# A change to a kernel

A Trainium2 kernel in raw Bass. Each change is traced through the code before it is run; then its result is given, and at the end why.

## The inputs

From the reference program:

~~~python
kernel_name = 'mk_macaron_d1_jaxref_r8_33ab12'
_drawn_inputs = setup_inputs
def setup_inputs(seed: int=0):
    np.random.seed(seed)
    _w = jnp.asarray
    def _L0_attn_setup():
        import jax, jax.numpy as jnp
        import numpy as np
        B, N, D = (4, 512, 128)
        EPS = 1e-05
        key = jax.random.key(seed)
        kx, kq, kk, kv, ka, kg, ko = jax.random.split(key, 7)
        s = D ** (-0.5)
        return {'x': jax.random.normal(kx, (B, N, D), dtype=jnp.float32), 'gamma': jnp.ones((D,), dtype=jnp.float32), 'wq': jax.random.normal(kq, (D, D), dtype=jnp.float32) * s, 'wk': jax.random.normal(kk, (D, D), dtype=jnp.float32) * s, 'wv': jax.random.normal(kv, (D, D), dtype=jnp.float32) * s, 'wa': jax.random.normal(ka, (D, 2 * D), dtype=jnp.float32) * s, 'wg': jax.random.normal(kg, (D, D), dtype=jnp.float32) * s, 'wo': jax.random.normal(ko, (D, D), dtype=jnp.float32) * s}
    _L0_attn_in = _L0_attn_setup()
    def _L0_ffn_setup():
        import jax, jax.numpy as jnp
        import numpy as np
        BLOCK = 16
        _GRID = jnp.array([0.0, 0.5, 1.0, 1.5, 2.0, 3.0, 4.0, 6.0], dtype=jnp.float32)
        _MID = jnp.array([0.25, 0.75, 1.25, 1.75, 2.5, 3.5, 5.0], dtype=jnp.float32)
        def fp4_quant_dequant(x):
            shape = x.shape
            xb = x.reshape(shape[:-1] + (shape[-1] // BLOCK, BLOCK))
            scale = jnp.max(jnp.abs(xb), axis=-1, keepdims=True) / 6.0
            scale = jnp.maximum(scale, jnp.float32(1e-12))
            xn = xb / scale
            idx = jnp.searchsorted(_MID, jnp.abs(xn))
            q = _GRID[idx] * jnp.sign(xn) * scale
            return q.reshape(shape)
        def fp4_linear(x, w):
            xq = fp4_quant_dequant(x)
            wq = fp4_quant_dequant(w)
            return jnp.einsum('bsk,nk->bsn', xq, wq)
        key = jax.random.key(seed)
        k1, k2, k3, k4 = jax.random.split(key, 4)
        H, I = (128, 352)
        x = jax.random.normal(k1, (4, 512, H), dtype=jnp.float32)
        w_gate = jax.random.normal(k2, (I, H), dtype=jnp.float32) * 0.02
        w_up = jax.random.normal(k3, (I, H), dtype=jnp.float32) * 0.02
        w_down = jax.random.normal(k4, (H, I), dtype=jnp.float32) * 0.02
        return {'x': x, 'w_gate': w_gate, 'w_up': w_up, 'w_down': w_down}
    _L0_ffn_in = _L0_ffn_setup()
    _d = {'L0_attn_x': _L0_attn_in['x'], 'L0_attn_gamma': _L0_attn_in['gamma'], 'L0_attn_wq': _L0_attn_in['wq'], 'L0_attn_wk': _L0_attn_in['wk'], 'L0_attn_wv': _L0_attn_in['wv'], 'L0_attn_wa': _L0_attn_in['wa'], 'L0_attn_wg': _L0_attn_in['wg'], 'L0_attn_wo': _L0_attn_in['wo'], 'L0_ffn_w_gate': _L0_ffn_in['w_gate'], 'L0_ffn_w_up': _L0_ffn_in['w_up'], 'L0_ffn_w_down': _L0_ffn_in['w_down']}
    _x0 = _d['L0_attn_x']
    _d['L0_attn_x'] = jax.random.normal(jax.random.fold_in(jax.random.key(seed), 1), (8, 256, 128), dtype=_x0.dtype)
    del _x0
    return _d
def setup_inputs(seed=0):
    import zlib
    import numpy as np
    out = dict(_drawn_inputs(seed))
    spreads = {'L0_attn_gamma': (1.0, 0.2)}
    factors = {'L0_ffn_w_gate': 4.936, 'L0_ffn_w_up': 4.626, 'L0_ffn_w_down': 4.722}
    for name, (base, spread) in spreads.items():
        noise = np.random.default_rng([zlib.crc32(name.encode()), seed]).standard_normal(out[name].shape)
        drawn = base * np.exp(spread * noise) if base else spread * noise
        out[name] = jnp.asarray(drawn.astype(out[name].dtype))
    for name, factor in factors.items():
        out[name] = (out[name] * factor).astype(out[name].dtype)
    return out
~~~

## The kernel

This version passes the check below. Parts that the changes do not touch are left out, as marked.

~~~python
from contextlib import ExitStack
import concourse.bass as bass
import numpy as np
from concourse import mybir
ALU = mybir.AluOpType
ACT = mybir.ActivationFunctionType
AX = mybir.AxisListType
F32 = mybir.dt.float32
BF16 = mybir.dt.bfloat16
P = 128
BANK = 512
BLOCK = 16
EPS = 1e-5
SIXTH = float(np.float32(1.0 / 6.0))
SCALE_MIN = 1e-12
TIE_DOWN = 1.0 + 2.0 ** -22
SQUARE_SCALE = float(2.0 ** 11 / np.sqrt(6.0))
MAGIC = float(2 ** 15 * round(4.0 / 3.0 * 2 ** 22 / 2 ** 15))
TO_INTEGER = float(1.5 * 2 ** 23)
TINY = 1e-18
def wait(eng, sem, value):
    if isinstance(value, int) and value <= 0:
        return
    eng.wait_ge(sem, value)
def macaron(nc, x, gamma, wq, wk, wv, wa, wg, wo, w_gate, w_up, w_down, out):
    B, N, D = x.shape
    I = w_gate.shape[0]
    assert D == P and N == 2 * P
    TILES = B * N // P
    PAIRS = TILES // 2
    XB = 2 * D // BLOCK
    HB = 2 * I // BLOCK
    PD = 2 * D
    PI = 2 * I
    CH = [(c, min(P, I - c)) for c in range(0, I, P)]
    NCH = len(CH)
    GU_COLS = 2 * NCH * D
    W_COLS = GU_COLS + I
    REST = CH[-1][1]
    LOADS = 4
    TL = TILES // LOADS
    CHUNK = BANK
    CHUNKS = B * N // CHUNK
    SEQS = CHUNK // N
    CHUNK_TILES = CHUNK // P
    x_v = x.rearrange("b (s p) d -> p (b s) d", p=P)
    out_v = out.rearrange("b (s p) d -> p (b s) d", p=P)
    with ExitStack() as ctx:
        def sb(name, shape, dt=F32):
            return ctx.enter_context(nc.sbuf_tensor(name, shape, dt))
        def sem(name):
            return ctx.enter_context(nc.semaphore(name))
        psum = ctx.enter_context(nc.psum_tensor("psum", [P, 8, BANK], F32))
        x_tok = sb("x_tok", [P, TILES, D])
# ... lines 55 to 64 left out
        w_sq = sb("w_sq", [P, W_COLS], BF16)
        w_round = sb("w_round", [P, W_COLS])
# ... lines 67 to 77 left out
        mean = sb("mean", [P, TILES])
        mean_var = sb("mean_var", [P, TILES, 2])
        norm_sq = sb("norm_sq", [P, TILES])
        norm_scale = sb("norm_scale", [P, TILES])
        x_norm = sb("x_norm", [P, 2, PD])
        x_amax = sb("x_amax", [P, 2, XB])
        x_nscale = sb("x_nscale", [P, 2, XB])
        x_inv = sb("x_inv", [P, 2, XB])
        x_val = sb("x_val", [P, 2, PD])
        x_sq = sb("x_sq", [P, 2, PD], BF16)
        x_round = sb("x_round", [P, 2, PD])
        x_fp4 = sb("x_fp4", [P, 2, PD])
        x_T = sb("x_T", [P, 2, PD])
        silu = sb("silu", [P, 2, 2, I])
        hid = sb("hid", [P, 2, PI])
        h_amax = sb("h_amax", [P, 2, HB])
        h_nscale = sb("h_nscale", [P, 2, HB])
        h_inv = sb("h_inv", [P, 2, HB])
        h_val = sb("h_val", [P, 2, PI])
        h_sq = sb("h_sq", [P, 2, PI], BF16)
        h_round = sb("h_round", [P, 2, PI])
        h_fp4 = sb("h_fp4", [P, 2, PI])
        h_T = sb("h_T", [P, 2, 2, NCH, P])
        L = B * N
# ... lines 102 to 120 left out
        GATE, UP, XT, HT, DOWN = 0, 2, 4, 5, 7
        A_RI, A_QK, A_VG, A_XT = 0, 2, 5, 4
        A_OUT = 0
# ... lines 124 to 141 left out
        w_amaxed = sem("w_amaxed")
        w_scaled = sem("w_scaled")
        w_inverse = sem("w_inverse")
        w_valued = sem("w_valued")
        w_squared = sem("w_squared")
        w_added = sem("w_added")
        w_rounded = sem("w_rounded")
# ... lines 149 to 154 left out
        pair_stated = [sem(f"pair_stated{t}") for t in range(2)]
        pair_varied = [sem(f"pair_varied{t}") for t in range(2)]
        norm_squared = sem("norm_squared")
        norm_ready = sem("norm_ready")
        x_normed = sem("x_normed")
        x_amaxed = sem("x_amaxed")
        x_scaled = sem("x_scaled")
        x_inverse = sem("x_inverse")
        x_valued = sem("x_valued")
        x_squared = sem("x_squared")
        x_added = sem("x_added")
        x_rounded = sem("x_rounded")
        x_fp4ed = sem("x_fp4ed")
        x_turned = sem("x_turned")
# ... lines 169 to 172 left out
        h_amaxed = sem("h_amaxed")
        h_scaled = sem("h_scaled")
        h_inverse = sem("h_inverse")
        h_valued = sem("h_valued")
        h_squared = sem("h_squared")
        h_added = sem("h_added")
        h_rounded = sem("h_rounded")
        h_fp4ed = sem("h_fp4ed")
        h_turned = sem("h_turned")
        h_T_ready = sem("h_T_ready")
        down_ready = sem("down_ready")
# ... lines 184 to 222 left out
        attn_added = sem("attn_added")
        def wait_apart(eng, sem, value):
            eng.wait_ge(consts, 1)
            eng.wait_ge(sem, value)
        def blocks(ap, n):
            return ap.rearrange("p (b k) -> p b k", k=BLOCK)
        def spread(ap, n):
            return ap.unsqueeze(2).to_broadcast([P, n, BLOCK])
        block = ctx.enter_context(nc.Block())
        @block.sync
        def _(sp):
            for n in range(LOADS):
                sp.dma_start(x_tok[:, n * TL:(n + 1) * TL, :], x_v[:, n * TL:(n + 1) * TL, :]).then_inc(x_in[n], 16)
            sp.dma_start(gamma_col[:, :], gamma.rearrange("(p o) -> p o", o=1)).then_inc(gamma_in, 16)
            for n, w in enumerate((wq, wk, wv, wg)):
                sp.dma_start(proj_raw[:, 2 + n, :], w).then_inc(proj_in, 16)
            sp.dma_start(proj_raw[:, 0:2, :], wa.rearrange("k (c n) -> k c n", c=2)).then_inc(proj_in, 16)
            sp.dma_start(wo_sb[:, :], wo).then_inc(proj_in, 16)
            with sp.Fori(0, PAIRS) as i:
                sp.wait_ge(ffn_added, PAIRS + 3 + i)
                sp.dma_start(out_v[:, bass.ds(2 * i, 2), :], x_tok[:, bass.ds(2 * i, 2), :]).then_inc(out_done, 16)
            sp.wait_ge(out_done, 16 * PAIRS)
        @block.tensor
        def _(pe):
            def turn_x(i, slot):
                pe.wait_ge(x_fp4ed, i + 1)
                wait(pe, x_T_ready, i)
                for t in range(2):
                    mm = nc.tensor.transpose(psum[:, XT, t * P:(t + 1) * P],
                                             x_fp4[:, slot, t * D:(t + 1) * D], ident[:, :])
                mm.then_inc(x_turned, 1)
            def gate_up_mm(i, slot):
                pe.wait_ge(x_T_ready, i + 1)
                wait(pe, hid_ready, i)
                for t in range(2):
                    nc.tensor.matmul(psum[:, GATE + t, 0:I], x_T[:, slot, t * P:(t + 1) * P], gate_T[:, :],
                                     start=True, stop=True)
                    mm = nc.tensor.matmul(psum[:, UP + t, 0:I], x_T[:, slot, t * P:(t + 1) * P], up_T[:, :],
                                          start=True, stop=True)
                mm.then_inc(gate_up, 1)
            def turn_h(i, slot):
                pe.wait_ge(h_fp4ed, i + 1)
                pe.wait_ge(h_T_ready, i + 1)
                for t in range(2):
                    for c, (at, n) in enumerate(CH):
                        mm = nc.tensor.transpose(psum[0:n, HT + t, c * P:(c + 1) * P],
                                                 h_fp4[:, slot, t * I + at:t * I + at + n], ident[:, :])
                mm.then_inc(h_turned, 1)
            def down_mm(i, slot):
                pe.wait_ge(h_T_ready, i + 2)
                pe.wait_ge(ffn_added, i + 2)
                for t in range(2):
                    for c, (at, n) in enumerate(CH):
                        mm = nc.tensor.matmul(psum[:, DOWN, t * D:(t + 1) * D],
                                              h_T[0:n, slot, t, c, :], down_T[0:n, c, :],
                                              start=(c == 0), stop=(c == NCH - 1))
                mm.then_inc(down_ready, 1)
            def ffn(first):
                def step(i, slot):
                    turn_h(i - 1, 1 - slot)
                    turn_x(i + 1, 1 - slot)
                    gate_up_mm(i + 1, 1 - slot)
                    down_mm(i - 1, 1 - slot)
                turn_x(first, 0)
                if first == 0:
                    pe.wait_ge(w_ready, 2)
                gate_up_mm(first, 0)
                turn_x(first + 1, 1)
                if first == 0:
                    turn_down_weights()
                gate_up_mm(first + 1, 1)
                if first == 0:
                    pe.wait_ge(w_ready, 4)
                    pe.wait_ge(ht_pad, 1)
                step(first + 1, 1)
                with pe.Fori((first + 2) // 2, (first + PAIRS - 2) // 2) as j:
                    for s in range(2):
                        step(2 * j + s, s)
                step(first + PAIRS - 2, 0)
                for s in range(2):
                    turn_h(first + PAIRS - 2 + s, s)
                    down_mm(first + PAIRS - 2 + s, s)
            def turn_down_weights():
                pe.wait_ge(w_fp4ed, 2)
                for c, (at, n) in enumerate(CH):
                    mm = nc.tensor.transpose(psum[0:n, DOWN, c * P:(c + 1) * P],
                                             w_raw[:, GU_COLS + at:GU_COLS + at + n], ident[:, :])
                mm.then_inc(w_turned, 1)
# ... lines 311 to 318 left out
            def turn_a(i, slot):
                pe.wait_ge(a_normed, 2 * i + 2)
                wait(pe, a_T_ready, i)
                for t in range(2):
                    mm = nc.tensor.transpose(psum[:, A_XT, t * P:(t + 1) * P],
                                             a_norm[:, slot, t * D:(t + 1) * D], ident[:, :])
                mm.then_inc(a_turned, 1)
# ... lines 326 to 363 left out
        def _(act):
            def square_weights(n, a, b):
                act.wait_ge(w_valued, n)
                nc.scalar.activation(w_sq[:, a:b], w_raw[:, a:b], ACT.Square, scale=SQUARE_SCALE).then_inc(w_squared, 1)
            def down_weights():
                square_weights(2, GU_COLS, W_COLS)
                act.wait_ge(w_turned, 3)
                nc.scalar.copy(down_T[:, 0:NCH - 1, :], psum[:, DOWN, 0:(NCH - 1) * P].rearrange("p (c n) -> p c n", n=D)
                               ).then_inc(w_ready, 1)
                nc.scalar.copy(down_T[0:REST, NCH - 1, :], psum[0:REST, DOWN, (NCH - 1) * P:NCH * P]).then_inc(w_ready, 1)
            def square_x(i, slot):
                act.wait_ge(x_valued, i + 1)
                nc.scalar.activation(x_sq[:, slot, :], x_val[:, slot, :], ACT.Square,
                                     scale=SQUARE_SCALE).then_inc(x_squared, 1)
            def copy_x(i, slot):
                act.wait_ge(x_turned, i + 1)
                wait(act, gate_up, i - 1)
                nc.scalar.copy(x_T[:, slot, :], xT_ps).then_inc(x_T_ready, 1)
            def silu_gate(i, slot):
                act.wait_ge(gate_up, i + 1)
                nc.scalar.activation(silu[:, slot, :, :], gate_ps, ACT.Silu).then_inc(silu_ready, 1)
            def square_h(i, slot):
                act.wait_ge(h_valued, i + 1)
                nc.scalar.activation(h_sq[:, slot, :], h_val[:, slot, :], ACT.Square,
                                     scale=SQUARE_SCALE).then_inc(h_squared, 1)
            def copy_h(i, slot):
                act.wait_ge(h_turned, i + 3)
                act.wait_ge(down_ready, i + 1)
                nc.scalar.copy(h_T[:, slot, :, :, :].rearrange("p t c k -> p t (c k)"), hT_ps).then_inc(h_T_ready, 1)
            def ffn(first):
                def step(i, slot):
                    copy_h(i - 1, 1 - slot)
                    copy_x(i + 1, 1 - slot)
                    square_h(i, slot)
                    square_x(i + 2, slot)
                    silu_gate(i + 1, 1 - slot)
                square_x(first, 0)
                copy_x(first, 0)
                square_x(first + 1, 1)
                copy_x(first + 1, 1)
                silu_gate(first, 0)
                if first == 0:
                    down_weights()
                square_h(first, 0)
                square_x(first + 2, 0)
                silu_gate(first + 1, 1)
                step(first + 1, 1)
                with act.Fori((first + 2) // 2, (first + PAIRS - 2) // 2) as j:
                    for s in range(2):
                        step(2 * j + s, s)
                last = first + PAIRS - 2
                copy_h(last - 1, 1)
                copy_x(last + 1, 1)
                square_h(last, 0)
                silu_gate(last + 1, 1)
                copy_h(last, 0)
                square_h(last + 1, 1)
                copy_h(last + 1, 1)
            act.dma_start(w_raw[:, 0:(NCH - 1) * D].rearrange("p (c k) -> p c k", k=D),
                          w_gate[0:(NCH - 1) * P, :].rearrange("(c p) k -> p c k", p=P)).then_inc(w_in, 16)
            act.dma_start(w_raw[0:REST, (NCH - 1) * D:NCH * D], w_gate[(NCH - 1) * P:I, :]).then_inc(w_in, 16)
# ... lines 425 to 436 left out
            def copy_a(i, slot):
                act.wait_ge(a_turned, i + 1)
                wait(act, projected, i - 1)
                nc.scalar.copy(a_T[:, slot, :], psum[:, A_XT, 0:PD]).then_inc(a_T_ready, 1)
            def take(i, slot):
                act.wait_ge(projected, i + 1)
                wait(act, kv_ready, i - 1)
                wait(act, q_gate_ready, i - 1)
                wait(act, radius2_ready, i - 1)
                nc.scalar.copy(qk[:, slot, :, :].rearrange("p h n -> p (h n)"), psum[:, A_QK + slot, :]).then_inc(qk_copied, 1)
                nc.scalar.activation(a_sq[:, slot, :, :].rearrange("p h n -> p (h n)"), psum[:, A_RI + slot, :],
                                     ACT.Square).then_inc(a_squared, 1)
                nc.scalar.activation(gate[:, slot, :], psum[:, A_VG + slot, N:2 * N], ACT.Silu).then_inc(gate_ready, 1)
# ... lines 450 to 479 left out
            for c in range(CHUNKS):
# ... lines 481 to 485 left out
                nc.scalar.activation(cosine[:, at], cosine[:, at], ACT.Sin, scale=float(-2 * np.pi),
                                     bias=half_pi[:, 0:1]).then_inc(cos_ready, 1)
            ffn(PAIRS)
        @block.gpsimd
        def _(pool):
            def layer_norm_scale(first, n, done, count):
                at = slice(first, first + n)
                pool.wait_ge(varied, done)
                nc.gpsimd.tensor_scalar(norm_sq[:, at], mean_var[:, at, 1], EPS, None, ALU.add).then_inc(norm_squared, 1)
                nc.gpsimd.tensor_copy(mean[:, at], mean_var[:, at, 0]).then_inc(norm_ready, 1)
                pool.wait_ge(norm_squared, count)
                nc.gpsimd.tensor_tensor(norm_scale[:, at], norm_sq[:, at], minus_half[:, 0:n], ALU.pow).then_inc(norm_ready, 1)
            def value_x(i, slot):
                pool.wait_ge(x_inverse, i + 1)
                nc.gpsimd.tensor_tensor(blocks(x_val[:, slot, :], XB), blocks(x_norm[:, slot, :], XB),
                                        spread(x_inv[:, slot, :], XB), ALU.mult).then_inc(x_valued, 1)
            def value_h(i, slot):
                pool.wait_ge(h_inverse, i + 1)
                nc.gpsimd.tensor_tensor(blocks(h_val[:, slot, :], HB), blocks(hid[:, slot, :], HB),
                                        spread(h_inv[:, slot, :], HB), ALU.mult).then_inc(h_valued, 1)
            def fp4_h(i, slot):
                pool.wait_ge(h_rounded, i + 1)
                pool.wait_ge(h_turned, i + 1)
                nc.gpsimd.tensor_tensor(blocks(h_fp4[:, slot, :], HB), blocks(h_round[:, slot, :], HB),
                                        spread(h_nscale[:, slot, :], HB), ALU.mult).then_inc(h_fp4ed, 1)
            def attn_norm_scale(i, slot, varied):
                at = bass.ds(2 * i, 2)
                wait_apart(pool, pair_varied[0], varied)
                wait_apart(pool, pair_varied[1], varied)
                nc.gpsimd.tensor_scalar(pair_sq[:, slot, :], pair_mean_var[:, slot, :, 1], D + EPS, EPS * EPS,
                                        ALU.mult, ALU.add).then_inc(norm_squared, 1)
                nc.gpsimd.tensor_copy(mean[:, at], pair_mean_var[:, slot, :, 0]).then_inc(norm_ready, 1)
                pool.wait_ge(norm_squared, i + 2)
                nc.gpsimd.tensor_tensor(norm_scale[:, at], pair_sq[:, slot, :], minus_half[:, 0:2], ALU.pow
                                        ).then_inc(norm_ready, 1)
            def ffn(first):
                value_x(first, 0)
                value_x(first + 1, 1)
                for s in range(2):
                    value_h(first + s, s)
                    value_x(first + s + 2, s)
                    fp4_h(first + s, s)
                with pool.Fori((first + 2) // 2, (first + PAIRS - 2) // 2) as j:
                    i = 2 * j
                    for s in range(2):
                        value_h(i + s, s)
                        value_x(i + s + 2, s)
                        if first == 0:
                            attn_norm_scale(i + s - 2, s, i + s + 1)
                        fp4_h(i + s, s)
                for s in range(2):
                    value_h(first + PAIRS - 2 + s, s)
                    if first == 0:
                        attn_norm_scale(PAIRS - 4 + s, s, PAIRS - 1 + s)
                    fp4_h(first + PAIRS - 2 + s, s)
                if first == 0:
                    for s in range(2):
                        attn_norm_scale(PAIRS - 2 + s, s, PAIRS + 1 + s)
            nc.gpsimd.memset(warm[:, :], 0.0).then_inc(warm_zero, 1)
            nc.gpsimd.memset(ident[:, :], 0.0).then_inc(ident_zero, 1)
            nc.gpsimd.memset(minus_half[:, :], -0.5).then_inc(consts, 1)
            nc.gpsimd.memset(half_pi[:, :], float(np.pi / 2)).then_inc(consts, 1)
            nc.gpsimd.memset(tiny[:, :], TINY).then_inc(consts, 1)
            nc.gpsimd.memset(zeros[:, :], 0.0).then_inc(consts, 1)
            pool.wait_ge(ident_zero, 1)
            nc.gpsimd.affine_select(out=ident[:, :], in_=ident[:, :], compare_op=ALU.not_equal, fill=1.0,
                                    base=0, pattern=[[-1, P]], channel_multiplier=1).then_inc(ident_ready, 1)
            pool.wait_ge(consts, 1)
            layer_norm_scale(0, TILES, TILES, 1)
            pool.wait_ge(gamma_in, 16)
# ... lines 556 to 581 left out
            def turn_kv(c):
                at = bass.ds(c * CHUNK, CHUNK)
                pool.wait_ge(sin_ready, c + 1)
                nc.gpsimd.tensor_tensor(y_half[:, at], kv[:, at], sine[:, at], ALU.mult).then_inc(kv_turned, 1)
                pool.wait_ge(cos_ready, c + 1)
                nc.gpsimd.tensor_tensor(denom[:, at], kv[:, at], cosine[:, at], ALU.mult).then_inc(kv_turned, 1)
            def sine_back(c):
                at = bass.ds(c * CHUNK, CHUNK)
                pool.wait_ge(scanned, 2 * c + 1)
                nc.gpsimd.tensor_tensor(y_half[:, at], sine[:, at], tangent[:, at], ALU.mult).then_inc(sin_back, 1)
# ... lines 592 to 600 left out
        def _(dve):
# ... lines 602 to 611 left out
            nc.vector.memset(w_raw[REST:P, (2 * NCH - 1) * D:2 * NCH * D], 0.0).then_inc(w_pad, 1)
            def tile_stats(t, t_slot, out, done):
                nc.vector.bn_stats(stats[:, t_slot, :], x_tok[:, bass.ds(t, 1), :].rearrange("p a b -> p (a b)")
                                   ).then_inc(stated, 1)
                dve.wait_ge(stated, done)
                nc.vector.bn_aggr(out, stats[:, t_slot, :]).then_inc(varied, 1)
            def normed(out, t):
                at = bass.ds(t, 1)
                return nc.vector.tensor_scalar(out, x_tok[:, at, :].rearrange("p a b -> p (a b)"),
                                               mean[:, at], norm_scale[:, at], ALU.subtract, ALU.mult)
            def scales(amax, nscale, inv, amaxed, scaled, inverse, done):
                dve.wait_ge(amaxed, done)
                nc.vector.tensor_scalar(nscale, amax, -SIXTH, -SCALE_MIN, ALU.mult, ALU.min).then_inc(scaled, 1)
                nc.vector.tensor_scalar(inv, amax, SIXTH * TIE_DOWN, SCALE_MIN * TIE_DOWN, ALU.mult, ALU.max
                                        ).then_inc(scaled, 1)
                dve.wait_ge(scaled, 2 * done)
                nc.vector.reciprocal(inv, inv).then_inc(inverse, 1)
            def scales_x(i, slot):
                dve.wait_ge(x_normed, 2 * i + 2)
                nc.vector.tensor_reduce(x_amax[:, slot, :], blocks(x_norm[:, slot, :], XB), AX.X, ALU.max,
                                        apply_absolute_value=True).then_inc(x_amaxed, 1)
                scales(x_amax[:, slot, :], x_nscale[:, slot, :], x_inv[:, slot, :], x_amaxed, x_scaled, x_inverse, i + 1)
            def rounding(out, sq, val, squared, added, rounded, done):
                dve.wait_ge(squared, done)
                nc.vector.scalar_tensor_tensor(out=out, in0=sq, scalar=MAGIC, in1=val, op0=ALU.add, op1=ALU.add
                                               ).then_inc(added, 1)
                dve.wait_ge(added, done)
                nc.vector.scalar_tensor_tensor(out=out, in0=sq, scalar=MAGIC, in1=out, op0=ALU.add, op1=ALU.subtract
                                               ).then_inc(rounded, 1)
            def round_x(i, slot):
                rounding(x_round[:, slot, :], x_sq[:, slot, :], x_val[:, slot, :], x_squared, x_added, x_rounded, i + 1)
                dve.wait_ge(x_rounded, i + 1)
                wait(dve, x_turned, i - 1)
                nc.vector.tensor_tensor(blocks(x_fp4[:, slot, :], XB), blocks(x_round[:, slot, :], XB),
                                        spread(x_nscale[:, slot, :], XB), ALU.mult).then_inc(x_fp4ed, 1)
            def hidden(i, slot):
                dve.wait_ge(silu_ready, i + 1)
                nc.vector.tensor_tensor(hid[:, slot, :].rearrange("p (t n) -> p t n", t=2), silu[:, slot, :, :], up_ps,
                                        ALU.mult).then_inc(hid_ready, 1)
                dve.wait_ge(hid_ready, i + 1)
                nc.vector.tensor_reduce(h_amax[:, slot, :], blocks(hid[:, slot, :], HB), AX.X, ALU.max,
                                        apply_absolute_value=True).then_inc(h_amaxed, 1)
            def scales_h(i, slot):
                scales(h_amax[:, slot, :], h_nscale[:, slot, :], h_inv[:, slot, :], h_amaxed, h_scaled, h_inverse, i + 1)
            def round_h(i, slot):
                rounding(h_round[:, slot, :], h_sq[:, slot, :], h_val[:, slot, :], h_squared, h_added, h_rounded, i + 1)
            def ffn(first):
                def enter(k, slot, norms):
                    dve.wait_ge(norm_ready, 2 * norms)
                    for t in range(2):
                        normed(x_norm[:, slot, t * D:(t + 1) * D], 2 * k + t).then_inc(x_normed, 1)
                    scales_x(first + k, slot)
                def leave(k, slot):
                    at = x_tok[:, bass.ds(2 * k, 2), :]
                    dve.wait_ge(down_ready, first + k + 3)
                    nc.vector.scalar_tensor_tensor(out=at, in0=down_ps.rearrange("p (t d) -> p t d", t=2),
                                                   scalar=0.5, in1=at, op0=ALU.mult, op1=ALU.add).then_inc(ffn_added, 1)
                def attn_stats(k, slot):
                    wait_apart(dve, ffn_added, k + 3)
                    for t in range(2):
                        nc.vector.bn_stats(stats[:, t, :], x_tok[:, bass.ds(2 * k + t, 1), :].rearrange("p a b -> p (a b)")
                                           ).then_inc(pair_stated[t], 1)
                    for t in range(2):
                        wait_apart(dve, pair_stated[t], k + 3)
                        nc.vector.bn_aggr(pair_mean_var[:, slot, t, :], stats[:, t, :]).then_inc(pair_varied[t], 1)
                def step(k, slot, norms=0, ahead=True, behind=2):
                    hidden(first + k, slot)
                    scales_h(first + k, slot)
                    if ahead:
                        enter(k + 2, slot, norms)
                    if behind > 1 and first == 0:
                        attn_stats(k - 2, slot)
                    round_h(first + k, slot)
                    if ahead:
                        round_x(first + k + 2, slot)
                    if behind > 0:
                        leave(k - 1, 1 - slot)
                base = 1 if first == 0 else PAIRS + 2
                per = 0 if first == 0 else 1
                enter(0, 0, base)
                enter(1, 1, base)
                round_x(first, 0)
                round_x(first + 1, 1)
                if first == 0:
                    weights_down()
                for s in range(2):
                    step(s, s, base + per, behind=s)
                with dve.Fori(1, PAIRS // 2 - 1) as j:
                    for s in range(2):
                        step(2 * j + s, s, base + per * (j + 1))
                for s in range(2):
                    step(PAIRS - 2 + s, s, ahead=False)
                if first == 0:
                    attn_stats(PAIRS - 2, 0)
                leave(PAIRS - 1, 1)
                if first == 0:
                    attn_stats(PAIRS - 1, 1)
            def weights(n, a, b):
                ba, bb = a // BLOCK, b // BLOCK
                w, amax, nscale, inv = w_raw[:, a:b], w_amax[:, ba:bb], w_nscale[:, ba:bb], w_inv[:, ba:bb]
                nc.vector.tensor_reduce(amax, blocks(w, bb - ba), AX.X, ALU.max, apply_absolute_value=True
                                        ).then_inc(w_amaxed, 1)
                scales(amax, nscale, inv, w_amaxed, w_scaled, w_inverse, n)
                dve.wait_ge(w_inverse, n)
                nc.vector.tensor_tensor(blocks(w, bb - ba), blocks(w, bb - ba), spread(inv, bb - ba), ALU.mult
                                        ).then_inc(w_valued, 1)
                rounding(w_round[:, a:b], w_sq[:, a:b], w, w_squared, w_added, w_rounded, n)
                dve.wait_ge(w_rounded, n)
                nc.vector.tensor_tensor(blocks(w, bb - ba), blocks(w_round[:, a:b], bb - ba), spread(nscale, bb - ba),
                                        ALU.mult).then_inc(w_fp4ed, 1)
            def weights_down():
                dve.wait_ge(wd_in, 16)
                weights(2, GU_COLS, W_COLS)
# ... lines 725 to 732 left out
            def norm_a(i, slot, first):
                dve.wait_ge(norm_ready, 2 * i + 4)
                if not first:
                    dve.wait_ge(a_turned, i - 1)
                for t in range(2):
                    normed(a_norm[:, slot, t * D:(t + 1) * D], 2 * i + t).then_inc(a_normed, 1)
# ... lines 739 to 827 left out
_INS = ["L0_attn_x", "L0_attn_gamma", "L0_attn_wq", "L0_attn_wk", "L0_attn_wv", "L0_attn_wa", "L0_attn_wg", "L0_attn_wo",
        "L0_ffn_w_gate", "L0_ffn_w_up", "L0_ffn_w_down"]
_OUTS = [((8, 256, 128), "float32")]
def kernel(**inputs):
# ... lines 832 to 837 left out
    for name in _INS:
        a = _np.ascontiguousarray(inputs[name])
        arrays[f"in_{name}_dram"] = a
        args.append(nc.dram_tensor(f"in_{name}_dram", a.shape, _mybir.dt.from_np(a.dtype), kind="ExternalInput").ap())
    for i, (shape, dtype) in enumerate(_OUTS):
        dt = _mybir.dt.from_np(_np.dtype(dtype))
        args.append(nc.dram_tensor(f"out_{i}_dram", shape, dt, kind="ExternalOutput").ap())
# ... lines 845 to 848 left out
~~~

## The check

Each version is built for the chip and then run in the instruction-level simulator with its race detector on. The run must end, and the outputs must be finite and agree with the reference within bounds. A version can fail by a data race, a semaphore race, a deadlock, NaN or inf, wrong values, a read of memory that it has not written, or a refusal by the build. The simulator fills memory that was never written with NaN and refuses most reads of bytes that still belong to an earlier tile.

## Change 1, to the kernel above

~~~diff
--- before.py
+++ after.py
@@ -78,6 +78,7 @@
         mean = sb("mean", [P, TILES])
         mean_var = sb("mean_var", [P, TILES, 2])
         norm_sq = sb("norm_sq", [P, TILES])
+        norm_shift = sb("norm_shift", [P, TILES])
         norm_scale = sb("norm_scale", [P, TILES])
         x_norm = sb("x_norm", [P, 2, PD])
         x_amax = sb("x_amax", [P, 2, XB])
@@ -155,6 +156,7 @@
         pair_stated = [sem(f"pair_stated{t}") for t in range(2)]
         pair_varied = [sem(f"pair_varied{t}") for t in range(2)]
         norm_squared = sem("norm_squared")
+        mean_turned = sem("mean_turned")
         norm_ready = sem("norm_ready")
         x_normed = sem("x_normed")
         x_amaxed = sem("x_amaxed")
@@ -224,6 +226,16 @@
         def wait_apart(eng, sem, value):
             eng.wait_ge(consts, 1)
             eng.wait_ge(sem, value)
+        def there(k):
+            return not isinstance(k, int) or 0 <= k < PAIRS
+        def steps(eng, first, step):
+            for k in range(2):
+                step(first + k, k, k)
+            with eng.Fori((first + 2) // 2, (first + PAIRS - 2) // 2) as j:
+                for s in range(2):
+                    step(2 * j + s, 2 * j + (s - first), s)
+            for k in range(PAIRS - 2, PAIRS + 2):
+                step(first + k, k, k % 2)
         def blocks(ap, n):
             return ap.rearrange("p (b k) -> p b k", k=BLOCK)
         def spread(ap, n):
@@ -278,30 +290,23 @@
                                               start=(c == 0), stop=(c == NCH - 1))
                 mm.then_inc(down_ready, 1)
             def ffn(first):
-                def step(i, slot):
-                    turn_h(i - 1, 1 - slot)
-                    turn_x(i + 1, 1 - slot)
-                    gate_up_mm(i + 1, 1 - slot)
-                    down_mm(i - 1, 1 - slot)
+                def step(i, k, slot):
+                    if there(k - 2):
+                        turn_h(i - 2, slot)
+                    if there(k + 1):
+                        turn_x(i + 1, 1 - slot)
+                        gate_up_mm(i + 1, 1 - slot)
+                    if there(k - 2):
+                        down_mm(i - 2, slot)
                 turn_x(first, 0)
                 if first == 0:
                     pe.wait_ge(w_ready, 2)
                 gate_up_mm(first, 0)
-                turn_x(first + 1, 1)
                 if first == 0:
                     turn_down_weights()
-                gate_up_mm(first + 1, 1)
-                if first == 0:
                     pe.wait_ge(w_ready, 4)
                     pe.wait_ge(ht_pad, 1)
-                step(first + 1, 1)
-                with pe.Fori((first + 2) // 2, (first + PAIRS - 2) // 2) as j:
-                    for s in range(2):
-                        step(2 * j + s, s)
-                step(first + PAIRS - 2, 0)
-                for s in range(2):
-                    turn_h(first + PAIRS - 2 + s, s)
-                    down_mm(first + PAIRS - 2 + s, s)
+                steps(pe, first, step)
             def turn_down_weights():
                 pe.wait_ge(w_fp4ed, 2)
                 for c, (at, n) in enumerate(CH):
@@ -371,6 +376,16 @@
                 nc.scalar.copy(down_T[:, 0:NCH - 1, :], psum[:, DOWN, 0:(NCH - 1) * P].rearrange("p (c n) -> p c n", n=D)
                                ).then_inc(w_ready, 1)
                 nc.scalar.copy(down_T[0:REST, NCH - 1, :], psum[0:REST, DOWN, (NCH - 1) * P:NCH * P]).then_inc(w_ready, 1)
+            def norm_x(i, k, slot, first):
+                if first == 0 and slot == 0 and isinstance(i, int):
+                    act.wait_ge(norm_ready, 2)
+                elif first > 0 and slot == 0:
+                    wait_apart(act, norm_ready, i + PAIRS + 4)
+                for t in range(2):
+                    at = bass.ds(2 * k + t, 1)
+                    nc.scalar.activation(x_norm[:, slot, t * D:(t + 1) * D], x_tok[:, at, :].rearrange("p a b -> p (a b)"),
+                                         ACT.Identity, scale=norm_scale[:, at], bias=norm_shift[:, at]
+                                         ).then_inc(x_normed, 1)
             def square_x(i, slot):
                 act.wait_ge(x_valued, i + 1)
                 nc.scalar.activation(x_sq[:, slot, :], x_val[:, slot, :], ACT.Square,
@@ -391,34 +406,28 @@
                 act.wait_ge(down_ready, i + 1)
                 nc.scalar.copy(h_T[:, slot, :, :, :].rearrange("p t c k -> p t (c k)"), hT_ps).then_inc(h_T_ready, 1)
             def ffn(first):
-                def step(i, slot):
-                    copy_h(i - 1, 1 - slot)
-                    copy_x(i + 1, 1 - slot)
-                    square_h(i, slot)
-                    square_x(i + 2, slot)
-                    silu_gate(i + 1, 1 - slot)
+                def step(i, k, slot):
+                    if there(k + 2):
+                        norm_x(i + 2, k + 2, slot, first)
+                    if there(k - 2):
+                        copy_h(i - 2, slot)
+                    if there(k + 1):
+                        copy_x(i + 1, 1 - slot)
+                    if there(k + 2):
+                        square_x(i + 2, slot)
+                    if there(k + 1):
+                        silu_gate(i + 1, 1 - slot)
+                    if there(k):
+                        square_h(i, slot)
+                norm_x(first, 0, 0, first)
+                norm_x(first + 1, 1, 1, first)
                 square_x(first, 0)
                 copy_x(first, 0)
                 square_x(first + 1, 1)
-                copy_x(first + 1, 1)
                 silu_gate(first, 0)
                 if first == 0:
                     down_weights()
-                square_h(first, 0)
-                square_x(first + 2, 0)
-                silu_gate(first + 1, 1)
-                step(first + 1, 1)
-                with act.Fori((first + 2) // 2, (first + PAIRS - 2) // 2) as j:
-                    for s in range(2):
-                        step(2 * j + s, s)
-                last = first + PAIRS - 2
-                copy_h(last - 1, 1)
-                copy_x(last + 1, 1)
-                square_h(last, 0)
-                silu_gate(last + 1, 1)
-                copy_h(last, 0)
-                square_h(last + 1, 1)
-                copy_h(last + 1, 1)
+                steps(act, first, step)
             act.dma_start(w_raw[:, 0:(NCH - 1) * D].rearrange("p (c k) -> p c k", k=D),
                           w_gate[0:(NCH - 1) * P, :].rearrange("(c p) k -> p c k", p=P)).then_inc(w_in, 16)
             act.dma_start(w_raw[0:REST, (NCH - 1) * D:NCH * D], w_gate[(NCH - 1) * P:I, :]).then_inc(w_in, 16)
@@ -492,13 +501,22 @@
                 at = slice(first, first + n)
                 pool.wait_ge(varied, done)
                 nc.gpsimd.tensor_scalar(norm_sq[:, at], mean_var[:, at, 1], EPS, None, ALU.add).then_inc(norm_squared, 1)
-                nc.gpsimd.tensor_copy(mean[:, at], mean_var[:, at, 0]).then_inc(norm_ready, 1)
+                nc.gpsimd.tensor_scalar(norm_shift[:, at], mean_var[:, at, 0], -1.0, None, ALU.mult).then_inc(mean_turned, 1)
                 pool.wait_ge(norm_squared, count)
                 nc.gpsimd.tensor_tensor(norm_scale[:, at], norm_sq[:, at], minus_half[:, 0:n], ALU.pow).then_inc(norm_ready, 1)
+                pool.wait_ge(mean_turned, 1 if first + n == TILES and done == TILES else count - PAIRS)
+                pool.wait_ge(norm_ready, 2 * count - 1)
+                nc.gpsimd.tensor_tensor(norm_shift[:, at], norm_shift[:, at], norm_scale[:, at], ALU.mult
+                                        ).then_inc(norm_ready, 1)
             def value_x(i, slot):
                 pool.wait_ge(x_inverse, i + 1)
                 nc.gpsimd.tensor_tensor(blocks(x_val[:, slot, :], XB), blocks(x_norm[:, slot, :], XB),
                                         spread(x_inv[:, slot, :], XB), ALU.mult).then_inc(x_valued, 1)
+            def fp4_x(i, slot):
+                pool.wait_ge(x_rounded, i + 1)
+                wait(pool, x_turned, i - 1)
+                nc.gpsimd.tensor_tensor(blocks(x_fp4[:, slot, :], XB), blocks(x_round[:, slot, :], XB),
+                                        spread(x_nscale[:, slot, :], XB), ALU.mult).then_inc(x_fp4ed, 1)
             def value_h(i, slot):
                 pool.wait_ge(h_inverse, i + 1)
                 nc.gpsimd.tensor_tensor(blocks(h_val[:, slot, :], HB), blocks(hid[:, slot, :], HB),
@@ -519,28 +537,21 @@
                 nc.gpsimd.tensor_tensor(norm_scale[:, at], pair_sq[:, slot, :], minus_half[:, 0:2], ALU.pow
                                         ).then_inc(norm_ready, 1)
             def ffn(first):
-                value_x(first, 0)
-                value_x(first + 1, 1)
+                def step(i, k, slot):
+                    if there(k + 2):
+                        value_x(i + 2, slot)
+                    if there(k):
+                        value_h(i, slot)
+                    if there(k - 1):
+                        fp4_h(i - 1, 1 - slot)
+                    if there(k + 2):
+                        fp4_x(i + 2, slot)
+                    if there(k - 2) and first == 0:
+                        attn_norm_scale(i - 2, slot, i + 1)
                 for s in range(2):
-                    value_h(first + s, s)
-                    value_x(first + s + 2, s)
-                    fp4_h(first + s, s)
-                with pool.Fori((first + 2) // 2, (first + PAIRS - 2) // 2) as j:
-                    i = 2 * j
-                    for s in range(2):
-                        value_h(i + s, s)
-                        value_x(i + s + 2, s)
-                        if first == 0:
-                            attn_norm_scale(i + s - 2, s, i + s + 1)
-                        fp4_h(i + s, s)
-                for s in range(2):
-                    value_h(first + PAIRS - 2 + s, s)
-                    if first == 0:
-                        attn_norm_scale(PAIRS - 4 + s, s, PAIRS - 1 + s)
-                    fp4_h(first + PAIRS - 2 + s, s)
-                if first == 0:
-                    for s in range(2):
-                        attn_norm_scale(PAIRS - 2 + s, s, PAIRS + 1 + s)
+                    value_x(first + s, s)
+                    fp4_x(first + s, s)
+                steps(pool, first, step)
             nc.gpsimd.memset(warm[:, :], 0.0).then_inc(warm_zero, 1)
             nc.gpsimd.memset(ident[:, :], 0.0).then_inc(ident_zero, 1)
             nc.gpsimd.memset(minus_half[:, :], -0.5).then_inc(consts, 1)
@@ -619,51 +630,56 @@
                 at = bass.ds(t, 1)
                 return nc.vector.tensor_scalar(out, x_tok[:, at, :].rearrange("p a b -> p (a b)"),
                                                mean[:, at], norm_scale[:, at], ALU.subtract, ALU.mult)
-            def scales(amax, nscale, inv, amaxed, scaled, inverse, done):
-                dve.wait_ge(amaxed, done)
+            def block_amax(amax, src, n):
+                return nc.vector.tensor_reduce(amax, blocks(src, n), AX.X, ALU.max, apply_absolute_value=True)
+            def block_scale(amax, nscale, inv, scaled):
                 nc.vector.tensor_scalar(nscale, amax, -SIXTH, -SCALE_MIN, ALU.mult, ALU.min).then_inc(scaled, 1)
                 nc.vector.tensor_scalar(inv, amax, SIXTH * TIE_DOWN, SCALE_MIN * TIE_DOWN, ALU.mult, ALU.max
                                         ).then_inc(scaled, 1)
-                dve.wait_ge(scaled, 2 * done)
-                nc.vector.reciprocal(inv, inv).then_inc(inverse, 1)
-            def scales_x(i, slot):
+            def round_add(out, sq, val):
+                return nc.vector.scalar_tensor_tensor(out=out, in0=sq, scalar=MAGIC, in1=val, op0=ALU.add, op1=ALU.add)
+            def round_subtract(out, sq):
+                return nc.vector.scalar_tensor_tensor(out=out, in0=sq, scalar=MAGIC, in1=out, op0=ALU.add, op1=ALU.subtract)
+            def amax_x(i, slot):
                 dve.wait_ge(x_normed, 2 * i + 2)
-                nc.vector.tensor_reduce(x_amax[:, slot, :], blocks(x_norm[:, slot, :], XB), AX.X, ALU.max,
-                                        apply_absolute_value=True).then_inc(x_amaxed, 1)
-                scales(x_amax[:, slot, :], x_nscale[:, slot, :], x_inv[:, slot, :], x_amaxed, x_scaled, x_inverse, i + 1)
-            def rounding(out, sq, val, squared, added, rounded, done):
-                dve.wait_ge(squared, done)
-                nc.vector.scalar_tensor_tensor(out=out, in0=sq, scalar=MAGIC, in1=val, op0=ALU.add, op1=ALU.add
-                                               ).then_inc(added, 1)
-                dve.wait_ge(added, done)
-                nc.vector.scalar_tensor_tensor(out=out, in0=sq, scalar=MAGIC, in1=out, op0=ALU.add, op1=ALU.subtract
-                                               ).then_inc(rounded, 1)
-            def round_x(i, slot):
-                rounding(x_round[:, slot, :], x_sq[:, slot, :], x_val[:, slot, :], x_squared, x_added, x_rounded, i + 1)
-                dve.wait_ge(x_rounded, i + 1)
-                wait(dve, x_turned, i - 1)
-                nc.vector.tensor_tensor(blocks(x_fp4[:, slot, :], XB), blocks(x_round[:, slot, :], XB),
-                                        spread(x_nscale[:, slot, :], XB), ALU.mult).then_inc(x_fp4ed, 1)
+                block_amax(x_amax[:, slot, :], x_norm[:, slot, :], XB).then_inc(x_amaxed, 1)
+            def scale_x(i, slot):
+                dve.wait_ge(x_amaxed, i + 1)
+                wait(dve, x_fp4ed, i - 1)
+                block_scale(x_amax[:, slot, :], x_nscale[:, slot, :], x_inv[:, slot, :], x_scaled)
+            def invert_x(i, slot):
+                dve.wait_ge(x_scaled, 2 * i + 2)
+                nc.vector.reciprocal(x_inv[:, slot, :], x_inv[:, slot, :]).then_inc(x_inverse, 1)
+            def add_x(i, slot):
+                dve.wait_ge(x_squared, i + 1)
+                round_add(x_round[:, slot, :], x_sq[:, slot, :], x_val[:, slot, :]).then_inc(x_added, 1)
+            def subtract_x(i, slot):
+                dve.wait_ge(x_added, i + 1)
+                round_subtract(x_round[:, slot, :], x_sq[:, slot, :]).then_inc(x_rounded, 1)
             def hidden(i, slot):
                 dve.wait_ge(silu_ready, i + 1)
                 nc.vector.tensor_tensor(hid[:, slot, :].rearrange("p (t n) -> p t n", t=2), silu[:, slot, :, :], up_ps,
                                         ALU.mult).then_inc(hid_ready, 1)
+            def amax_h(i, slot):
                 dve.wait_ge(hid_ready, i + 1)
-                nc.vector.tensor_reduce(h_amax[:, slot, :], blocks(hid[:, slot, :], HB), AX.X, ALU.max,
-                                        apply_absolute_value=True).then_inc(h_amaxed, 1)
-            def scales_h(i, slot):
-                scales(h_amax[:, slot, :], h_nscale[:, slot, :], h_inv[:, slot, :], h_amaxed, h_scaled, h_inverse, i + 1)
-            def round_h(i, slot):
-                rounding(h_round[:, slot, :], h_sq[:, slot, :], h_val[:, slot, :], h_squared, h_added, h_rounded, i + 1)
+                block_amax(h_amax[:, slot, :], hid[:, slot, :], HB).then_inc(h_amaxed, 1)
+            def scale_h(i, slot):
+                dve.wait_ge(h_amaxed, i + 1)
+                wait(dve, h_fp4ed, i - 1)
+                block_scale(h_amax[:, slot, :], h_nscale[:, slot, :], h_inv[:, slot, :], h_scaled)
+            def invert_h(i, slot):
+                dve.wait_ge(h_scaled, 2 * i + 2)
+                nc.vector.reciprocal(h_inv[:, slot, :], h_inv[:, slot, :]).then_inc(h_inverse, 1)
+            def add_h(i, slot):
+                dve.wait_ge(h_squared, i + 1)
+                round_add(h_round[:, slot, :], h_sq[:, slot, :], h_val[:, slot, :]).then_inc(h_added, 1)
+            def subtract_h(i, slot):
+                dve.wait_ge(h_added, i + 1)
+                round_subtract(h_round[:, slot, :], h_sq[:, slot, :]).then_inc(h_rounded, 1)
             def ffn(first):
-                def enter(k, slot, norms):
-                    dve.wait_ge(norm_ready, 2 * norms)
-                    for t in range(2):
-                        normed(x_norm[:, slot, t * D:(t + 1) * D], 2 * k + t).then_inc(x_normed, 1)
-                    scales_x(first + k, slot)
-                def leave(k, slot):
+                def leave(i, k):
                     at = x_tok[:, bass.ds(2 * k, 2), :]
-                    dve.wait_ge(down_ready, first + k + 3)
+                    dve.wait_ge(down_ready, i + 3)
                     nc.vector.scalar_tensor_tensor(out=at, in0=down_ps.rearrange("p (t d) -> p t d", t=2),
                                                    scalar=0.5, in1=at, op0=ALU.mult, op1=ALU.add).then_inc(ffn_added, 1)
                 def attn_stats(k, slot):
@@ -674,48 +690,54 @@
                     for t in range(2):
                         wait_apart(dve, pair_stated[t], k + 3)
                         nc.vector.bn_aggr(pair_mean_var[:, slot, t, :], stats[:, t, :]).then_inc(pair_varied[t], 1)
-                def step(k, slot, norms=0, ahead=True, behind=2):
-                    hidden(first + k, slot)
-                    scales_h(first + k, slot)
-                    if ahead:
-                        enter(k + 2, slot, norms)
-                    if behind > 1 and first == 0:
+                def step(i, k, slot):
+                    if there(k):
+                        hidden(i, slot)
+                    if there(k + 2):
+                        amax_x(i + 2, slot)
+                    if there(k):
+                        amax_h(i, slot)
+                    if there(k + 2):
+                        scale_x(i + 2, slot)
+                    if there(k):
+                        scale_h(i, slot)
+                    if there(k + 2):
+                        invert_x(i + 2, slot)
+                    if there(k):
+                        invert_h(i, slot)
+                    if there(k - 1):
+                        add_h(i - 1, 1 - slot)
+                    if there(k + 2):
+                        add_x(i + 2, slot)
+                    if there(k - 1):
+                        subtract_h(i - 1, 1 - slot)
+                    if there(k - 2):
+                        leave(i - 2, k - 2)
+                    if there(k + 2):
+                        subtract_x(i + 2, slot)
+                    if there(k - 2) and first == 0:
                         attn_stats(k - 2, slot)
-                    round_h(first + k, slot)
-                    if ahead:
-                        round_x(first + k + 2, slot)
-                    if behind > 0:
-                        leave(k - 1, 1 - slot)
-                base = 1 if first == 0 else PAIRS + 2
-                per = 0 if first == 0 else 1
-                enter(0, 0, base)
-                enter(1, 1, base)
-                round_x(first, 0)
-                round_x(first + 1, 1)
+                for stage in (amax_x, scale_x, invert_x, add_x, subtract_x):
+                    for s in range(2):
+                        stage(first + s, s)
                 if first == 0:
                     weights_down()
-                for s in range(2):
-                    step(s, s, base + per, behind=s)
-                with dve.Fori(1, PAIRS // 2 - 1) as j:
-                    for s in range(2):
-                        step(2 * j + s, s, base + per * (j + 1))
-                for s in range(2):
-                    step(PAIRS - 2 + s, s, ahead=False)
-                if first == 0:
-                    attn_stats(PAIRS - 2, 0)
-                leave(PAIRS - 1, 1)
-                if first == 0:
-                    attn_stats(PAIRS - 1, 1)
+                steps(dve, first, step)
             def weights(n, a, b):
                 ba, bb = a // BLOCK, b // BLOCK
                 w, amax, nscale, inv = w_raw[:, a:b], w_amax[:, ba:bb], w_nscale[:, ba:bb], w_inv[:, ba:bb]
-                nc.vector.tensor_reduce(amax, blocks(w, bb - ba), AX.X, ALU.max, apply_absolute_value=True
-                                        ).then_inc(w_amaxed, 1)
-                scales(amax, nscale, inv, w_amaxed, w_scaled, w_inverse, n)
+                block_amax(amax, w, bb - ba).then_inc(w_amaxed, 1)
+                dve.wait_ge(w_amaxed, n)
+                block_scale(amax, nscale, inv, w_scaled)
+                dve.wait_ge(w_scaled, 2 * n)
+                nc.vector.reciprocal(inv, inv).then_inc(w_inverse, 1)
                 dve.wait_ge(w_inverse, n)
                 nc.vector.tensor_tensor(blocks(w, bb - ba), blocks(w, bb - ba), spread(inv, bb - ba), ALU.mult
                                         ).then_inc(w_valued, 1)
-                rounding(w_round[:, a:b], w_sq[:, a:b], w, w_squared, w_added, w_rounded, n)
+                dve.wait_ge(w_squared, n)
+                round_add(w_round[:, a:b], w_sq[:, a:b], w).then_inc(w_added, 1)
+                dve.wait_ge(w_added, n)
+                round_subtract(w_round[:, a:b], w_sq[:, a:b]).then_inc(w_rounded, 1)
                 dve.wait_ge(w_rounded, n)
                 nc.vector.tensor_tensor(blocks(w, bb - ba), blocks(w_round[:, a:b], bb - ba), spread(nscale, bb - ba),
                                         ALU.mult).then_inc(w_fp4ed, 1)
~~~

### Trace

1. The diff, in order.
 - Buffers and semaphores: adds `norm_shift` [P,16] F32 (64 bytes a partition) and semaphore `mean_turned`.
 - Helpers: adds `there(k)` (an integer outside 0..PAIRS-1 is false, an expression is true) and `steps` (k = 0, 1; a loop; then k = PAIRS-2..PAIRS+1).
 - PE `ffn`: the h side moves from i-1 to i-2; the prologue keeps only `turn_x(first, 0)` and `gate_up_mm(first, 0)`. Banks GATE, UP, XT, HT, DOWN are unchanged.
 - ACT: new `norm_x` writes `x_norm`, increments `x_normed`, waits on `norm_ready`. The prologue and step are reordered.
 - Pool: `layer_norm_scale` writes `norm_shift` instead of `mean`. New `fp4_x` writes `x_fp4`, increments `x_fp4ed`. `ffn` is reordered.
 - DVE: `scales`, `rounding`, `enter`, `round_x` are split into `amax_x`, `scale_x`, `invert_x`, `add_x`, `subtract_x` and the h counterparts. The prologue runs stage by stage over two pairs. `weights` is written out inline.

2. Sizes: B=8, N=256, D=128, so TILES=16 and PAIRS=8. For first=0 the loop is `Fori(1, 3)`, so i = 2..5, and the tail is k = 6, 7, 8, 9. For first=8 the loop is `Fori(5, 7)`, so i = 10..13, k = 2..5. Every pair gets a step, and k = 8, 9 drain the h side.

3. New operands. `nc.gpsimd.tensor_scalar(norm_shift..., -1.0, None, ALU.mult)` touches only SBUF, and `fp4_x` has three SBUF operands, so the rule against GpSimd in PSUM is not met. In `norm_x` the scale and bias are [P,1] columns; the Trainium skill's ScalarE page allows [128,1] per-partition pointers for both. The formula scale·x + (−mean·scale) equals the old (x − mean)·scale up to rounding. The operands are legal.

4. Does `norm_shift` have a writer before `norm_x`, with correct counts? First call: scale raises `norm_ready` to 1, `mean_turned` is 1, the wait `2 * count - 1` is 1, and the product raises `norm_ready` to 2. ACT's first `norm_x` waits `norm_ready` 2. After eight `attn_norm_scale` calls the count is 18. If the left-out calls have count 10 upward, as the old `base = PAIRS + 2` implies, the first waits `mean_turned` 2 and `norm_ready` 19, and reaches 20. ACT waits `i + PAIRS + 4` = 8+8+4 = 20; at i = 10 it waits 22. The counts agree.

5. `mean` is no longer written by `layer_norm_scale`. Its printed remaining reader is `normed` in `norm_a`, behind `norm_ready` `2 * i + 4`, and `attn_norm_scale` still does the `tensor_copy` into `mean`. That closes.

6. Can `norm_x(i+2)` overwrite `x_norm` while pair i is still being read? ACT ran `square_x(i)` earlier, behind `act.wait_ge(x_valued, i + 1)`, and `value_x(i)` waited `x_inverse`, which follows `amax_x(i)`. Both readers have finished by then.

7. `fp4_x(i)` on Pool reads `x_round` and `x_nscale`. Their next writers, `add_x(i+2)` and `scale_x(i+2)`, come at or after `wait(dve, x_fp4ed, i - 1)`, which for pair i+2 asks for i+1, i.e. `fp4_x(i)`. `x_fp4` itself is guarded by `wait(pool, x_turned, i - 1)`. These reuses are ordered.

8. The prologue, with first = 0: does each queue's order let the others go on? Each queue blocks at its first unmet wait.
 DVE, from `for stage in (amax_x, scale_x, invert_x, add_x, subtract_x)` with s inside: amax 0, amax 1, scale 0, scale 1, invert 0, invert 1, add 0, add 1, subtract 0, subtract 1.
 ACT: `norm_x` 0, `norm_x` 1, `square_x(0)`, `copy_x(0)`, `square_x(1)`, `silu_gate(0)`.
 Pool: `value_x(0)`, `fp4_x(0)`, `value_x(1)`, `fp4_x(1)`.
 PE: `turn_x(0)`, then `gate_up_mm(0)`.

9. By hand.
 - ACT writes both `x_norm` slots; `x_normed` = 4.
 - DVE runs amax, scale and invert for both pairs; `scale_x`'s guard waits for i-1 ≤ 0 and is skipped. `x_inverse` = 2.
 - Pool runs `value_x(0)`; `x_valued` = 1. `fp4_x(0)` then needs `x_rounded` 1, still 0, so Pool stands there.
 - ACT runs `square_x(0)`; `x_squared` = 1. `copy_x(0)` then needs `x_turned` 1.
 - DVE runs `add_x(0)`; `x_added` = 1. `add_x(1)` then needs `dve.wait_ge(x_squared, 2)`; the count is 1.
 - PE `turn_x(0)` needs `x_fp4ed` 1, still 0.

10. Can any of the four move? `x_rounded` 1 comes only from `subtract_x(0)`, which is behind `add_x(1)` on DVE. `x_squared` 2 comes only from `square_x(1)`, which is behind `copy_x(0)` on ACT and also needs `x_valued` 2. `x_valued` 2 comes from `value_x(1)`, which is behind `fp4_x(0)` on Pool. `copy_x(0)` needs PE's `turn_x(0)`, which needs `fp4_x(0)`.
 So there are two closed cycles. One: DVE `add_x(1)` → ACT `square_x(1)` → Pool `value_x(1)` → Pool `fp4_x(0)` → DVE `subtract_x(0)` → DVE `add_x(1)`. Two: the same `square_x(1)` → `copy_x(0)` → `turn_x(0)` → `fp4_x(0)` → `subtract_x(0)`. The queues are in order, and a wait holds what follows it on its own queue.

11. Could another increment free it? The printed `x_squared`, `x_rounded` and `x_fp4ed` increments sit only in `square_x`, `subtract_x` and `fp4_x`. In the old prologue `round_x(first, 0)` finished pair 0 completely before `round_x(first + 1, 1)`, and Pool had both `value_x` calls first. No such order remains. Timing cannot help, since the cycle is in program order.

12. The remaining h side, briefly. `scale_h(i)` waits `h_fp4ed` i-1, and Pool issues `fp4_h(i-2)` in step i-1. `hid` of pair i-2 is free after `add_h(i-2)` waited `h_squared`. `silu` is covered by `gate_up_mm(i+1)` waiting `hid_ready` i+1. Nothing there fails sooner. Some left-out code (attention, recurrence, `from_psum`) comes later or does not touch these semaphores in the printed lines.

13. Weighing: the stop in the first `ffn(0)` prologue occurs on every schedule, before any output is stored. No illegal operand, uninitialised read or unordered access was found ahead of it. The forecast is a deadlock, with DVE in `add_x(1)`, ACT in `copy_x(0)`, Pool in `fp4_x(0)` and PE in `turn_x(0)`.

Verdict before the run: it deadlocks (chance of passing: 2 in 100).

### Result

The version deadlocked.

~~~text
DeadlockException: Deadlock detected!
simulate(): machine quiescent with 38 timeline(s) still parked — deadlock:
  core 0 I-1090: parked on SemWait { wait: SyncWait { sync_type: semaphore, id: 143, ant_name: Some("x_rounded"), wait_mode: sem_ge_imm, wait_value: Some(1), wait_reg: None }, receive_overhead_ns: 35 }
  core 0 I-1520: parked on SemWait { wait: SyncWait { sync_type: semaphore, id: 141, ant_name: Some("x_squared"), wait_mode: sem_ge_imm, wait_value: Some(2), wait_reg: None }, receive_overhead_ns: 7 }
[cut]
~~~

## Trying a fix

Step 10 found this fault: the printed waits, `x_rounded` 1 and `x_squared` 2, are Pool's in `fp4_x(0)` and DVE's in `add_x(1)`. The rest of the message is cut. DVE's prologue must finish pair 0 first, matching the pair order of the Pool and ACT queues.

~~~diff
--- before.py
+++ after.py
@@ -718,6 +718,6 @@
                     if there(k - 2) and first == 0:
                         attn_stats(k - 2, slot)
-                for stage in (amax_x, scale_x, invert_x, add_x, subtract_x):
-                    for s in range(2):
+                for s in range(2):
+                    for stage in (amax_x, scale_x, invert_x, add_x, subtract_x):
                         stage(first + s, s)
                 if first == 0:
~~~

`subtract_x(0)` now precedes `add_x(1)`, so `fp4_x(0)`, `turn_x(0)` and `copy_x(0)` complete, and `value_x(1)` and `square_x(1)` follow. Both calls of `ffn` use this loop. By hand, the later steps and the tail drain without a cycle, and no wait count changes. The remaining risk is a race among the new interleaved waits, or in a left-out line that relied on the old order. Passing is likelier than not. Chance of passing: 77 in 100.

The patched version passed the check.

The pass confirms that finishing pair 0's stages on DVE first opens the cycles, in both calls of `ffn`; it was not run on a chip. The patch cures the fault. It gives up the stage-by-stage interleaving of the two pairs in DVE's prologue, while the interleaved `step` stays. "Must finish pair 0 first" above is stricter than the fault requires: it is enough that `subtract_x(0)` comes before `add_x(1)`, so `amax_x`, `scale_x` and `invert_x` of pair 1 could stay ahead of `add_x(0)`. That order was not run. Moving Pool's `value_x` and ACT's `square_x` of pair 1 ahead is another place to mend.

## Why change 1 failed

The rule is that a wait holds everything behind it on its own queue, so the issue orders of all the queues must fit together. It comes from the code's waits and the Trainium skill's PSUM page, which calls the ScalarE, VectorE and GpSimdE queues strict FIFO. Before the change, `round_x(first, 0)` carried pair 0 through `x_fp4ed` first. A chip would hang too: the hang page names an unsatisfiable set of semaphore waits as a cause (not run).

The trace in hindsight. The forecast was right. Steps 8 to 10 decided it, with both cycles and the counts `x_squared` 1 and `x_rounded` 0, which agree with the parked waits for 2 and 1.

Step 1 is false in "the prologue keeps only `turn_x(first, 0)` and `gate_up_mm(first, 0)`": for `first == 0` it also keeps `turn_down_weights()` and the `w_ready` and `ht_pad` waits. This does not touch the finding.

Step 4 rests on left-out calls for "count 10 upward"; the patched version keeps those waits and ran to the end. The deadlock settles step 11's doubt whether anything else could free the waits. The visible message does not show the ACT and PE positions that step 13 gives. No second fault showed.

To carry over. When a per-item prologue is turned into stages that run over two items on one engine, write out each engine's issue order and check that no other engine issues, ahead of a stage of item 1 that the staged engine waits for, a stage of item 0 that depends on what the staged engine issues only after that wait.
